# A change to a kernel

A Trainium2 kernel in Tile for eight cores. Each change is traced through the code before it is run; then its result is given, and at the end why.

## The inputs

From the reference program:

~~~python
kernel_name = 'mk_sandwich_d1_jaxref_r2_f2e052'
~~~

The reference program's inputs, by name, type and shape, before any split over the cores:

~~~text
L0_attn_x: bfloat16 [1, 8192, 512]
L0_attn_in_W: bfloat16 [512, 512]
L0_attn_in_b: bfloat16 [512]
L0_attn_log_dt: bfloat16 [512]
L0_attn_C: bfloat16 [512, 32, 2]
L0_attn_log_A_real: bfloat16 [512, 32]
L0_attn_A_imag: bfloat16 [512, 32]
L0_attn_D_skip: bfloat16 [512]
L0_attn_glu_W: bfloat16 [1024, 512]
L0_attn_glu_b: bfloat16 [1024]
L0_attn_out_W: bfloat16 [512, 512]
L0_attn_out_b: bfloat16 [512]
L0_ffn_gate_w1: bfloat16 [512, 512]
L0_ffn_gate_b1: bfloat16 [512]
L0_ffn_gate_w2: bfloat16 [8, 512]
L0_ffn_gate_b2: bfloat16 [8]
L0_ffn_W1: bfloat16 [2048, 512]
L0_ffn_b1: bfloat16 [2048]
L0_ffn_W2: bfloat16 [512, 2048]
L0_ffn_b2: bfloat16 [512]
L0_ffn_TW1: bfloat16 [8, 2048, 512]
L0_ffn_Tb1: bfloat16 [8, 2048]
L0_ffn_TW2: bfloat16 [8, 512, 2048]
L0_ffn_Tb2: bfloat16 [8, 512]
~~~

## The kernel

This version passes the check below. Parts that the changes do not touch are left out, as marked.

~~~python
import math
import concourse.bass as bass
from concourse import mybir
from concourse.libnrt import PhysicalAddress, get_dma_mask_from_physical, logical_to_physical_core_id
AF = mybir.ActivationFunctionType
ALU = mybir.AluOpType
AX = mybir.AxisListType
BF = mybir.dt.bfloat16
F32 = mybir.dt.float32
I32 = mybir.dt.int32
GROUPS = [list(range(8))]
CORES = ("core_a", "core_b", "hbm")
MAGIC = 12582912.0
TWO_PI = 6.283185
EPS = 1e-5
def input_shard_spec():
    return {
        "L0_attn_x": (None, CORES, None),
        "L0_attn_log_dt": (CORES,),
        "L0_attn_in_b": (CORES,),
        "L0_attn_C": (CORES, None, None),
        "L0_attn_log_A_real": (CORES, None),
# ... lines 23 to 29 left out
def kernel(tc, ins, outs):
    nc = tc.nc
    V, S, G, PE, SP = nc.vector, nc.scalar, nc.gpsimd, nc.tensor, nc.sync
    out = outs[0]
    I = {k.replace("L0_", ""): v for k, v in ins.items()}
    with (
        tc.sbuf_pool(name="persist", bufs=1) as pp,
        tc.psum_pool(name="psum", bufs=8) as ps,
        tc.tile_pool(name="dram", bufs=1, space=bass.MemoryType.DRAM) as dp,
    ):
        def bank(name, dt=F32):
            return ps.tile([128, 512] if dt == F32 else [128, 1024], dt, name=name, tag="bank")
        def rsqrt(y, v, t, V=V):
            V.tensor_scalar(t.bitcast(I32), v.bitcast(I32), 1, None, ALU.arith_shift_right)
            V.tensor_scalar(y.bitcast(I32), t.bitcast(I32), -1.0, float(0x5F3759DF), ALU.mult, ALU.add)
            for _ in range(2):
                V.scalar_tensor_tensor(t, y, -0.5, y, ALU.mult, ALU.mult)
                V.tensor_tensor(t, t, v, ALU.mult)
                V.scalar_tensor_tensor(y, t, 1.5, y, ALU.add, ALU.mult)
        def powh(y, v):
            G.tensor_tensor(y, v, mh[:, 0:1].to_broadcast(list(y.shape)), ALU.pow)
        def fill(n):
            fb_ = bank("fill")
            for _ in range(n):
                PE.matmul(fb_[:], idb[:], xt[:, 0], start=True, stop=True)
        mh = pp.tile([128, 1], F32, name="mh")
        G.memset(mh[:], -0.5)
        xt = pp.tile([128, 8, 512], BF, name="xt")
        xn = pp.tile([128, 8, 512], BF, name="xn")
        x1 = pp.tile([128, 8, 512], BF, name="x1")
        xn1T = pp.tile([128, 4, 1024], BF, name="xn1T")
        gluT = pp.tile([128, 4, 1024], BF, name="gluT")
        outT = pp.tile([128, 4, 512], BF, name="outT")
        gw1T = pp.tile([128, 4, 512], BF, name="gw1T")
        mv = pp.tile([128, 8, 2], F32, name="mv")
        idb = pp.tile([128, 128], BF, name="idb")
        rev = pp.tile([128, 128], BF, name="rev")
        nidb = pp.tile([128, 128], BF, name="nidb")
        sel = pp.tile([64, 2, 128], F32, name="sel")
        onesr = pp.tile([128, 128], BF, name="onesr")
        onesf = pp.tile([128, 128], F32, name="onesf")
        e0r = pp.tile([1, 128], BF, name="e0r")
        e0c = pp.tile([128, 1], F32, name="e0c")
        hsg = pp.tile([128, 4, 4], F32, name="hsg")
        gw2T = pp.tile([128, 4, 8], F32, name="gw2T")
        x_src = I["attn_x"][0].rearrange("(j p) f -> p j f", p=128)
        with tc.sbuf_pool(name="conv", bufs=1) as cp:
            T0 = cp.tile([128, 64, 128], BF, name="T0")
            F = cp.tile([128, 32, 128], BF, name="F")
            Pm = cp.tile([128, 32, 2, 3, 32], BF, name="Pm")
            Lm = cp.tile([128, 32, 128], BF, name="Lm")
            Qb = cp.tile([128, 32, 128], BF, name="Qb")
            rot = cp.tile([128, 2, 32, 64], BF, name="rot")
            Rt = cp.tile([128, 32, 64], F32, name="Rt")
            U = cp.tile([128, 8, 2, 4, 64], BF, name="U", tag="U")
            par = cp
            Cb = par.tile([64, 32, 2], BF, name="Cb")
            larb = par.tile([64, 32], BF, name="larb")
            aimb = par.tile([64, 32], BF, name="aimb")
            ldtb = par.tile([64, 1], BF, name="ldtb")
            Dsk = par.tile([1, 64], BF, name="Dsk")
            inb = par.tile([128, 64], BF, name="inb")
# ... lines 92 to 95 left out
            inN = par.tile([128, 4, 512], BF, name="inN", tag="nat", bufs=3)
# ... lines 97 to 101 left out
            ramp = par.tile([128, 128], BF, name="ramp")
            mask = par.tile([128, 32], BF, name="mask")
            G.iota(ramp[0:64], pattern=[[1, 128]], base=0, channel_multiplier=0, allow_small_or_imprecise_dtypes=True)
            G.memset(ramp[64:128], 1.0)
            G.memset(mask[:], 0.0)
# ... lines 107 to 110 left out
            for h in range(2):
                G.affine_select(sel[:, h].rearrange("c (k p) -> c k p", k=4), sel[:, h].rearrange("c (k p) -> c k p", k=4),
                                pattern=[[0, 4], [-2, 32]], compare_op=ALU.not_equal, fill=1.0, base=-h, channel_multiplier=1)
            G.memset(idb[:], 0.0)
            G.affine_select(idb[:], idb[:], pattern=[[-1, 128]], compare_op=ALU.not_equal, fill=1.0, base=0, channel_multiplier=1)
            G.memset(rev[:], 0.0)
            G.affine_select(rev[:], rev[:], pattern=[[1, 128]], compare_op=ALU.not_equal, fill=1.0, base=-127, channel_multiplier=1)
# ... lines 118 to 129 left out
            zer = par.tile([64, 128], BF, name="zer")
# ... lines 131 to 133 left out
            kpad = [dp.tile([16, 256], BF, name=f"kpad{q}") for q in range(4)]
            for q in range(4):
                SP.dma_start(out=kpad[q][:, 0:127], in_=zer[0:16, 0:127])
            def load_nat(rows):
                t = par.tile([128, 4, 512], BF, name="nat", tag="nat", bufs=3)
                SP.dma_start(out=t[:], in_=rows.rearrange("(c p) f -> p c f", p=128))
                return t
            nglu = [load_nat(I["attn_glu_W"][512 * hf:512 * hf + 512, :]) for hf in range(2)]
            nout = load_nat(I["attn_out_W"][:])
            gw2n = par.tile([8, 512], BF, name="gw2n")
            SP.dma_start(out=gw2n[:], in_=I["ffn_gate_w2"][:])
            vb = par.tile([12, 128], BF, name="vb")
            SP.dma_start(out=vb[0:8], in_=I["attn_glu_b"][:].rearrange("(c p) -> c p", p=128))
            SP.dma_start(out=vb[8:12], in_=I["ffn_gate_b1"][:].rearrange("(c p) -> c p", p=128))
            gb2 = pp.tile([128, 8], BF, name="gb2")
            SP.dma_start(out=gb2[:], in_=I["ffn_gate_b2"][:].partition_broadcast(128))
            ob = pp.tile([128, 512], BF, name="ob")
            SP.dma_start(out=ob[:], in_=I["attn_out_b"][:].partition_broadcast(128))
            bcol = pp.tile([128, 12], F32, name="bcol")
# ... lines 153 to 159 left out
            def sm(w=32, n=1):
                _c[0] += 1
                return chn.tile([64, n, w] if n > 1 else [64, w], F32, name=f"sm{_c[0]}")
            def tt(o, a, b, op):
                V.tensor_tensor(o, a, b, op)
# ... lines 165 to 168 left out
            XA = chn.tile([64, 2, 32], F32, name="XA")
            X = chn.tile([64, 5, 2, 32], F32, name="X")
            stats = lnp.tile([128, 8, 6], F32, name="stats")
            rs1 = lnp.tile([128, 3, 8], F32, name="rs1")
            rsx = pp.tile([128, 8], F32, name="rsx")
            inT = lnp.tile([128, 4, 512], BF, name="inT")
            def ln_stats(t):
                V.bn_stats(stats[:, t], xt[:, t])
                V.bn_aggr(mv[:, t], stats[:, t])
            def ln_scale(half):
                h4 = slice(4 * half, 4 * half + 4)
                V.tensor_scalar(rs1[:, 0, h4], mv[:, h4, 1], EPS, None, ALU.add)
                powh(rs1[:, 1, h4], rs1[:, 0, h4])
            side = []
            class Inter:
                def __getattr__(self, n):
                    fn = getattr(V, n)
                    def call(*args, **kw):
                        r = fn(*args, **kw)
                        if side:
                            side.pop(0)()
                        return r
                    return call
            W = Inter()
            def tc_(o, x, y, op):
                W.tensor_tensor(o, x, y, op)
            def later(fn, *args, **kw):
                side.append(lambda: fn(*args, **kw))
            class Later:
                def __getattr__(self, n):
                    return lambda *a_, **k_: later(getattr(V, n), *a_, **k_)
            L = Later()
            def later_stats(t):
                later(V.bn_stats, stats[:, t], xt[:, t])
                later(V.bn_aggr, mv[:, t], stats[:, t])
            def later_scale(half):
                h4 = slice(4 * half, 4 * half + 4)
                later(V.tensor_scalar, rs1[:, 0, h4], mv[:, h4, 1], EPS, None, ALU.add)
                rsqrt(rs1[:, 1, h4], rs1[:, 0, h4], rs1[:, 2, h4], V=L)
# ... lines 208 to 234 left out
            for h in range(2):
                PE.matmul(ra[:, 64 * h:64 * h + 64], sel[:, h], xa, start=True, stop=True)
            for h in range(2):
                PE.matmul(ra[64 * h:64 * h + 64, 128:160], xa, sel[:, h, 0:32], start=True, stop=True)
            isum = chn.tile([128, 2, 4], F32, name="isum")
            for c in range(4):
                ijk = lnp.tile([128, 512], BF, name="ijk", tag="ijk", bufs=2)
                S.activation(ijk[:], inN[:, c], AF.Copy, accum_out=isum[:, 0, c:c + 1])
            lhE = par.tile([64, 128], BF, name="lhE")
            ahi = par.tile([64, 128], BF, name="ahi")
            rr = par.tile([128, 32], F32, name="rr")
# ... lines 246 to 273 left out
            W.tensor_copy(Lc[:, 1], Xc[:, 1])
            def cmul(o, p, qr, qi, conj=False, eng=W):
                eng.tensor_tensor(T1[:], p[:], qr.unsqueeze(1).to_broadcast([64, 2, 32]), ALU.mult)
                eng.tensor_tensor(T2[:], p[:], qi.unsqueeze(1).to_broadcast([64, 2, 32]), ALU.mult)
                eng.tensor_tensor(o[:, 0], T1[:, 0], T2[:, 1], ALU.add if conj else ALU.subtract)
                if conj:
                    eng.tensor_tensor(o[:, 1], T1[:, 1], T2[:, 0], ALU.subtract)
                else:
                    eng.tensor_tensor(o[:, 1], T2[:, 0], T1[:, 1], ALU.add)
            N1, N2, Z = sm(32, 2), sm(32, 2), sm(32, 2)
            cmul(N1, Xc, Lc[:, 0], Lc[:, 1])
            cmul(N2, N1, Cf[:, 0], Cf[:, 1])
            uss = [lnp.tile([128, 8, 4, 64], BF, name="us", tag="us", bufs=2) for _ in range(2)]
            xTs = {}
            def x_flip(t0):
                pt = bank("pt", BF)
                for k, t in enumerate((t0, t0 + 1)):
                    for dc in range(4):
                        PE.transpose(pt[:, (k * 4 + dc) * 128:(k * 4 + dc + 1) * 128], xt[:, t, dc * 128:(dc + 1) * 128], rev[:])
                xTs[t0] = pt
            def x_evac(t0):
                xT = lnp.tile([128, 2, 4, 128], BF, name="xT", tag="xT", bufs=4)
                S.copy(xT[:].rearrange("p a b c -> p (a b c)"), xTs[t0][:])
                xTs[t0] = xT
            def in_proj(t):
                up = bank("up")
                for dc in range(4):
                    PE.matmul(up[:], xTs[t & ~1][:, t & 1, dc], inT[:, dc], start=dc == 0, stop=dc == 3)
                ups[t] = up
            ups = {}
            def in_scale(t):
                S.activation(uss[t // 4][:, :, t % 4, :], ups[t][:].rearrange("p (s c) -> p s c", s=8), AF.Copy, scale=rs1[:, 1, t:t + 1])
            def a2a_u(half):
                dst = U[:, :, half].rearrange("p r j h -> p r (j h)")
                with tc.collective(replica_groups=GROUPS, shared_outs=[U[:]], sems=1) as cc:
                    inc = cc.remote_dma_broadcast_einops(dst, uss[half][:].rearrange("p s j h -> p s (j h)"), remote_sem=cc.sems[0], rearrange="R p S f -> S p R f")
                    cc.wait_inc(cc.sems[0], inc, acquire=[U[:]])
            for half in range(2):
                pt = bank("pt", BF)
                for dd in range(2):
                    for oc in range(4):
                        dc = half * 2 + dd
                        PE.transpose(pt[:, (dd * 4 + oc) * 128:(dd * 4 + oc + 1) * 128], inN[:, oc, dc * 128:(dc + 1) * 128], idb[:])
                S.copy(inT[:, 2 * half:2 * half + 2].rearrange("p a b -> p (a b)"), pt[:])
            x_flip(0)
            x_evac(0)
# ... lines 320 to 322 left out
            def e_table(g):
                ep = bank("ep")
                PE.matmul(ep[:], lhE[:], Lm[0:64, 4 * g:4 * g + 4].rearrange("p a b -> p (a b)"), start=True, stop=True)
                S.activation(F[:, 4 * g:4 * g + 4].rearrange("p a b -> p (a b)"), ep[:], AF.Exp)
            lhs = par.tile([128, 3, 128], BF, name="lhs")
# ... lines 328 to 330 left out
            Gb = par.tile([128, 4, 8, 18], BF, name="Gb")
# ... lines 332 to 335 left out
            def permute_glu(hf):
                npt[hf] = par.tile([128, 4, 512], BF, name=f"np{hf}", tag="np_", bufs=2)
                for oc in range(4):
                    G.tensor_copy(npt[hf][:, oc].rearrange("p (q r k) -> p q r k", q=4, r=8),
                                  nglu[hf][:, oc].rearrange("p (r q k) -> p q r k", r=8, q=4))
# ... lines 341 to 350 left out
            warm = par.tile([1, 1], F32, name="warm")
            sc0 = par.tile([1, 1], F32, name="sc0")
            G.memset(sc0[:], 0.0)
            S.activation(warm[:], sc[0:1, 0, 0:1], AF.Sin)
            cmul(Z, N2, ar2[:], ai2[:], conj=True)
            m2, iz, it, ct = sm(), sm(), sm(), sm()
            tc_(T1[:], Z[:], Z[:], ALU.mult)
# ... lines 358 to 360 left out
            H, HR, HT, SG = sm(32, 3), sm(32, 3), sm(32, 3), sm()
# ... lines 362 to 373 left out
            def tap_weights():
                Dc, Gc, Dm2 = sm(32, 2), sm(32, 2), sm()
                L.tensor_tensor(H[:, 2], m2[:], iz[:], ALU.mult)
                rsqrt(HR[:, 2], H[:, 2], HT[:, 2], V=L)
                L.tensor_tensor(Dm2[:], H[:, 2], ena[:], ALU.mult)
                L.tensor_tensor(Dc[:], H[:, 0:2], Dm2[:].unsqueeze(1).to_broadcast([64, 2, 32]), ALU.mult)
                cmul(Gc, Dc, cosb[:], sinb[:], conj=True, eng=L)
                L.tensor_copy(X[:, 3], Gc[:])
                L.tensor_tensor(H[:, 2], H[:, 2], HR[:, 2], ALU.mult)
                L.tensor_copy(X[:, 4], dup(H[:, 2]))
# ... lines 384 to 391 left out
            def group(i):
                q, k = divmod(i, 4)
                if k < 2:
                    g = 2 * q + k
                    return lhs[:, 0], Lm[:, 4 * g:4 * g + 4].rearrange("p a b -> p (a b)")
                return lhs[:, k - 1], Lm[:, 8 * q:8 * q + 8, 0:64]
            def g_outer(i):
                l, rhs = group(i)
                bk[i] = bank("vp")
                PE.matmul(bk[i][:], l, rhs, start=True, stop=True, skip_group_check=True)
            def g_round(i):
                rb = par.tile([128, 512], BF, name="rb", tag="rb", bufs=3)
                V.tensor_scalar(rb[:], bk[i][:], MAGIC, MAGIC, ALU.add, ALU.subtract)
                PE.matmul(bk[i][:], nidb[:], rb[:], start=False, stop=True, skip_group_check=True)
            def g_sin(i):
                q, k = divmod(i, 4)
                if k < 2:
                    bk[i, "s"] = par.tile([128, 512], BF, name="sn", tag="sn", bufs=3)
                    dst = bk[i, "s"][:]
                else:
                    dst = rot[:, k - 2, 8 * q:8 * q + 8].rearrange("p a b -> p (a b)")
                S.activation(dst, bk[i][:], AF.Sin, scale=TWO_PI)
            def g_mul(i):
                q, k = divmod(i, 4)
                p8 = slice(8 * q, 8 * q + 8)
                if k < 2:
                    fg = F[:, 8 * q + 4 * k:8 * q + 4 * k + 4].rearrange("p a b -> p (a b)")
                    V.tensor_tensor(fg, fg, bk[i, "s"][:], ALU.mult)
                elif k == 3:
                    G.tensor_tensor(rot[:, :, p8], rot[:, :, p8], Dr[:, p8].unsqueeze(1).unsqueeze(3).to_broadcast([128, 2, 8, 64]), ALU.mult)
            tapbk = {}
            def tap_pe(q):
                kp = bank("kp")
                PE.matmul(kp[0:16, 0:128], Dsk[:, 16 * q:16 * q + 16], e0r[:], start=True, stop=False)
                gq = Gb[:, q].rearrange("p k x -> p (k x)")
                for k in range(8):
                    PE.matmul(kp[0:16, 0:128], gq[:, 16 * k:16 * k + 16], F[:, 8 * q + k], start=False, stop=k == 7)
                pt = bank("pt", BF)
                for k in range(8):
                    PE.transpose(pt[:, k * 128:(k + 1) * 128], F[:, 8 * q + k], idb[:])
                tapbk[q] = (pt, kp)
            def tap_out(q):
                kp = tapbk[q][1]
                kT = par.tile([16, 128], BF, name="kT", tag="kT", bufs=2)
                S.copy(kT[:], kp[0:16, 0:128])
                SP.dma_start(out=kpad[q][:, 127:255], in_=kT[:])
                p8 = slice(8 * q, 8 * q + 8)
# ... lines 439 to 445 left out
            def tap_act(q):
                pt, kp = tapbk[q]
                p8 = slice(8 * q, 8 * q + 8)
                src = pt[:].rearrange("p (a h c n) -> p (a h) c n", a=8, h=2, c=2)
                dst = Pm[:, p8].rearrange("p a h c n -> p (a h) c n")
                S.activation(dst[:, :, 0], src[:, :, 1], AF.Copy, scale=-1.0)
                S.copy(dst[:, :, 1], src[:, :, 0])
            def tap_dve(q):
                p8 = slice(8 * q, 8 * q + 8)
                dst = Pm[:, p8].rearrange("p a h c n -> p (a h) c n")
                (V if q in (0, 3) else G).tensor_copy(dst[:, :, 2], dst[:, :, 0])
            Dr = par.tile([128, 32], F32, name="Dr")
            def tap_spread():
                rg = bank("rg")
                for k in range(2):
                    for h in range(2):
                        PE.matmul(rg[64 * h:64 * h + 64, 32 * k:32 * k + 32], X[:, 3 + k].rearrange("p c n -> p (c n)"), sel[:, h, 0:32], start=True, stop=True)
                V.tensor_copy(Gb[0:64, :, :, 0], rg[0:64, 0:32].rearrange("p (q k) -> p q k", q=4))
                V.tensor_copy(Gb[64:128, :, :, 1], rg[64:128, 0:32].rearrange("p (q k) -> p q k", q=4))
                V.tensor_copy(Dr[:], rg[:, 32:64])
            def xs(k0, k1):
                return X[:, k0:k1].rearrange("p k c n -> p k (c n)")
            rp = bank("rp")
            for h in range(2):
                PE.matmul(rp[:, 0:384].rearrange("p (k h x) -> p h k x", k=3, h=2)[:, h], sel[:, h], xs(0, 3), start=True, stop=True)
            in_proj(2)
            hi = par.tile([128, 3, 128], BF, name="hi")
            S.copy(hi[:].rearrange("p k f -> p (k f)"), rp[:, 0:384])
            in_scale(1)
            x_evac(4)
# ... lines 476 to 520 left out
            yT = late.tile([128, 4, 1024], BF, name="yT")
            st = [dict() for _ in range(4)]
            ws = lambda n: late.tile([128, 512], BF, name=n, tag=n, bufs=4 if n[0] == "w" else 2)
            def ublk(h):
                return U[:, :, :, :, h].rearrange("p r a j -> p (r a j)")
            def rots(q):
                return (rot[:, k, 8 * q:8 * q + 8].rearrange("p a b -> p (a b)") for k in range(2))
            def u_bias(q, part=(slice(0, 2),)):
                for a_ in part:
                    uq = U[:, :, a_, :, 16 * q:16 * q + 16].rearrange("p r j h -> p r j h" if q == 0 else "p r a j h -> p (r a j) h")
                    G.tensor_tensor(uq, uq, inb[:, 16 * q:16 * q + 16].unsqueeze(1).to_broadcast([128, 64, 16]) if q else
                                    inb[:, 0:16].unsqueeze(1).unsqueeze(1).to_broadcast([128, 8, 4, 16]), ALU.add)
            def state_in(q):
                sp0, sp1 = bank("sp0"), bank("sp1")
                for k in range(8):
                    pr = 8 * q + k
                    for h2 in range(2):
                        o = slice(64 * h2, 64 * h2 + 64)
                        PE.matmul(sp0[o, 64 * k:64 * k + 64], Pm[:, pr, h2, 1:3].rearrange("p c n -> p (c n)"), ublk(2 * pr + h2), start=True, stop=True)
                        PE.matmul(sp1[o, 64 * k:64 * k + 64], Pm[:, pr, h2, 0:2].rearrange("p c n -> p (c n)"), ublk(2 * pr + h2), start=True, stop=True)
                st[q]["s"] = (sp0, sp1)
            def state_rot(q):
                sp0, sp1 = st[q]["s"]
                t1, t2 = ws("t1"), ws("t2")
                cq, sq = rots(q)
                V.tensor_tensor(t1[:], sp0[:], cq, ALU.mult)
                V.tensor_tensor(t2[:], sp1[:], sq, ALU.mult)
                st[q]["t"] = (t1, t2)
            def scan(q):
                (t1, t2), cq_sq = st[q]["t"], rots(q)
                cq, sq = cq_sq
                z, w1, w2 = ws("z"), ws("w1"), ws("w2")
                V.tensor_tensor(t1[:], t1[:], t2[:], ALU.add)
                V.tensor_tensor_scan(z[:], Rt[:, 8 * q:8 * q + 8].rearrange("p a b -> p (a b)"), t1[:], 0.0, ALU.mult, ALU.add)
                V.tensor_tensor(w1[:], z[:], cq, ALU.mult)
                V.tensor_tensor(w2[:], z[:], sq, ALU.mult)
                st[q]["w"] = (w1, w2)
            def near(q):
                yp = [bank("yp0"), bank("yp1")]
                for k in range(8):
                    for h2 in range(2):
                        h = 2 * (8 * q + k) + h2
                        PE.matmul(yp[h2][:, 64 * k:64 * k + 64], T0[:, h], ublk(h), start=k == 0, stop=False, skip_group_check=True)
                st[q]["y"] = yp
            def far(q):
                yp, (w1, w2) = st[q]["y"], st[q]["w"]
                for k in range(8):
                    pr = 8 * q + k
                    for h2 in range(2):
                        o = slice(64 * h2, 64 * h2 + 64)
                        PE.matmul(yp[h2][:, 64 * k + 1:64 * k + 64], F[o, pr], w1[o, 64 * k:64 * k + 63], start=False, stop=False, skip_group_check=True)
                        PE.matmul(yp[h2][:, 64 * k + 1:64 * k + 64], Qb[o, pr], w2[o, 64 * k:64 * k + 63], start=False, stop=True, skip_group_check=True)
                ys = late.tile([128, 8, 8, 16], BF, name="ys", tag="ys", bufs=2)
                for h2 in range(2):
                    dst = ys[:].rearrange("p s j (k h) -> p h k s j", h=2)[:, h2]
                    S.activation(dst, yp[h2][:].rearrange("p (k s j) -> p k s j", k=8, s=8), AF.Gelu)
                yr = late.tile([128, 8, 8, 16], BF, name="yr", tag="yr", bufs=2)
# ... lines 578 to 582 left out
            def collect(q):
                yl = late.tile([128, 8, 8, 16], BF, name="yl", tag="yl", bufs=2)
                for i, (j0, j1) in enumerate(((0, 4), (4, 8)) if q == 3 else ((0, 8),)):
                    pt = bank("pt", BF)
                    V.tensor_copy(yl[:, j0:j1], st[q]["r"][:].rearrange("p r j k -> p j r k")[:, j0:j1])
                    for j in range(j0, j1):
                        PE.transpose(pt[:, j * 128:(j + 1) * 128], yl[:, j].rearrange("p r k -> p (r k)"), idb[:])
                    src, dst = pt[:, 128 * j0:128 * j1], yT[:, q, 128 * j0:128 * j1]
                    last["yT"] = V.tensor_copy(dst, src) if q == 1 or i else S.copy(dst, src)
            def prep_glu(hf, q2_):
                pt = bank("pt", BF)
                for dq in range(2):
                    q = 2 * q2_ + dq
                    for oc in range(4):
                        PE.transpose(pt[:, (dq * 4 + oc) * 128:(dq * 4 + oc + 1) * 128], npt[hf][:, oc, 128 * q:128 * q + 128], idb[:])
                S.copy(gluT[:, 2 * q2_:2 * q2_ + 2, 512 * hf:512 * hf + 512], pt[:].rearrange("p (a b) -> p a b", a=2))
            def prep_out():
                osum = late.tile([128, 8], F32, name="osum")
                for half in range(2):
                    pt = bank("pt", BF)
                    for k in range(2):
                        for dblk in range(4):
                            oc = 2 * half + k
                            PE.transpose(pt[:, (k * 4 + dblk) * 128:(k * 4 + dblk + 1) * 128], nout[:, dblk, oc * 128:(oc + 1) * 128], idb[:])
                    for k in range(2):
                        oc = 2 * half + k
                        S.activation(outT[:, oc], pt[:, 512 * k:512 * k + 512], AF.Copy, accum_out=osum[:, oc:oc + 1])
                last["osum"] = osum
            def center_out():
                osum = last["osum"]
                V.tensor_scalar(osum[:, 4:8], osum[:, 0:4], 1.0 / 512, None, ALU.mult)
                for oc in range(4):
                    V.tensor_scalar(outT[:, oc], outT[:, oc], osum[:, 4 + oc:5 + oc], None, ALU.subtract)
            ngw = load_nat(I["ffn_gate_w1"][:])
            def prep_gate():
                for half in range(2):
                    pt = bank("pt", BF)
                    for k in range(2):
                        for oc in range(4):
                            dc = 2 * half + k
                            PE.transpose(pt[:, (k * 4 + oc) * 128:(k * 4 + oc + 1) * 128], ngw[:, oc, dc * 128:(dc + 1) * 128], idb[:])
                    last["gw", half] = pt
            def gate_evac():
                for half in range(2):
                    V.tensor_copy(gw1T[:, 2 * half:2 * half + 2].rearrange("p a b -> p (a b)"), last["gw", half][:])
            def prep_bias():
                pt = bank("pt", BF)
                for oc in range(4):
                    PE.transpose(pt[:, oc * 8:oc * 8 + 8], gw2n[:, oc * 128:(oc + 1) * 128], idb[0:8, 0:8])
                PE.transpose(pt[:, 32:44], vb[:], idb[0:12, 0:12])
                V.tensor_copy(gw2T[:].rearrange("p a b -> p (a b)"), pt[:, 0:32])
                V.tensor_copy(bcol[:], pt[:, 32:44])
# ... lines 635 to 657 left out
                        u_bias(q + 1)
                    tap_act(q)
                if 0 <= q - 1 < 4:
                    state_in(q - 1)
                if 0 <= q - 2 < 4:
                    scan(q - 2)
                if q == 0:
                    for k in range(4, 8):
                        g_outer(k)
                    for k in range(4, 6):
                        g_round(k)
                        g_sin(k)
                if q < 4:
                    tap_dve(q)
                if 0 <= q - 1 < 4:
                    state_rot(q - 1)
                if 0 < q < 3:
                    g_outer(i + 4)
                    g_outer(i + 5)
                    g_outer(i + 6)
                    g_outer(i + 7)
                if 0 < q < 4:
                    prep_glu((q - 1) // 2, (q - 1) % 2)
                if q == 5:
                    break
                if q >= 3:
                    near(q - 3)
                    far(q - 3)
            near(2)
            far(2)
            prep_out()
            near(3)
            far(3)
            prep_bias()
            S.activation(warm[:], sc0[:], AF.Sigmoid)
            collect(0)
            collect(1)
            center_out()
            prep_glu(1, 1)
            collect(2)
            prep_gate()
            fill(2)
            collect(3)
            gate_evac()
            vT = cp.tile([128, 4, 1024], BF, name="vT", tag="U")
            def glu(th_, oc):
                ts_ = slice(512 * th_, 512 * th_ + 512)
                zg, za = bank("zg"), bank("za")
                for q in range(4):
                    PE.matmul(zg[:], gluT[:, q, 512 + 128 * oc:640 + 128 * oc], yT[:, q, ts_], start=q == 0, stop=q == 3)
                for q in range(4):
                    PE.matmul(za[:], gluT[:, q, 128 * oc:128 * oc + 128], yT[:, q, ts_], start=q == 0, stop=q == 3)
                sg_ = late.tile([128, 512], BF, name="sg_", tag="z", bufs=2)
                S.activation(sg_[:], zg[:], AF.Sigmoid, bias=bcol[:, 4 + oc:5 + oc])
                V.scalar_tensor_tensor(vT[:, oc, ts_], za[:], bcol[:, oc:oc + 1], sg_[:], ALU.add, ALU.mult)
            ss = late.tile([128, 8, 8], F32, name="ss")
            zrow = pp.tile([128, 1], F32, name="zrow")
            V.memset(zrow[:], 0.0)
            rps = {}
            def out_mm(t0):
                for t in (t0, t0 + 1):
                    r = bank("r")
                    rps[t] = r
                    PE.matmul(r[:], idb[:], xn[:, t], start=True, stop=False)
                    for oc in range(4):
                        PE.matmul(r[:], vT[:, oc, 128 * t:128 * t + 128], outT[:, oc], start=False, stop=oc == 3)
                    jk = late.tile([128, 512], BF, name="jk", tag="t1", bufs=2)
                    S.activation(jk[:], r[:], AF.Square, accum_out=ss[:, 0, t:t + 1])
            def out_cov(t):
                jv = late.tile([128, 512], BF, name="jv", tag="t2", bufs=2)
                V.scalar_tensor_tensor(jv[:], rps[t][:], 2.0 / 512, xt[:, t], ALU.mult, ALU.mult, accum_out=ss[:, 1, t:t + 1])
            def cols(t0):
                return (ss[:, i, t0:t0 + 2] for i in range(8))
            def ln_a(t0):
                so, sx, vo, r1, tm, v2, r2, u = cols(t0)
                V.tensor_scalar(vo, so, 1.0 / 512, EPS, ALU.mult, ALU.add)
                powh(r1, vo)
            def ln_b(t0):
                so, sx, vo, r1, tm, v2, r2, u = cols(t0)
                V.scalar_tensor_tensor(u, so, 1.0 / 512, r1, ALU.mult, ALU.mult)
                V.tensor_tensor(u, u, sx, ALU.add)
                V.tensor_tensor(u, u, r1, ALU.mult)
                V.scalar_tensor_tensor(v2, u, EPS, mv[:, t0:t0 + 2, 1], ALU.add, ALU.add)
                V.tensor_scalar(v2, v2, EPS, None, ALU.max)
                powh(r2, v2)
            def ln_c(t0, part=(0, 1)):
                if 0 in part:
                    rps[-t0 - 1] = late.tile([128, 2, 512], BF, name="xq", tag="ys", bufs=2)
                xq = rps[-t0 - 1]
                for k in part:
                    t = t0 + k
                    V.scalar_tensor_tensor(x1[:, t], rps[t][:], ss[:, 3, t:t + 1], xt[:, t], ALU.mult, ALU.add)
                    V.tensor_scalar(xq[:, k], x1[:, t], mv[:, t, 0:1], ss[:, 6, t:t + 1], ALU.subtract, ALU.mult)
            def out_ln(t0):
                out_cov(t0)
                out_cov(t0 + 1)
                ln_a(t0)
                ln_b(t0)
                ln_c(t0)
            def flip(t0, apart=False):
                xq = rps[-t0 - 1]
                pt = bank("pt", BF)
                for k in range(2):
                    for dc in range(4):
                        PE.transpose(pt[:, dc * 256 + k * 128:dc * 256 + k * 128 + 128], xq[:, k, dc * 128:(dc + 1) * 128], idb[:])
                    if apart:
                        S.copy(xn1T[:, :, 128 * (t0 + k):128 * (t0 + k) + 128], pt[:].rearrange("p (a b) -> p a b", a=4)[:, :, 128 * k:128 * k + 128])
                if not apart:
                    S.copy(xn1T[:, :, 128 * t0:128 * t0 + 256], pt[:].rearrange("p (a b) -> p a b", a=4))
            def gate(t0, split=False):
                for oc in range(4):
                    hp = bank("hp")
                    for dc in range(4):
                        PE.matmul(hp[:, 0:256], gw1T[:, dc, 128 * oc:128 * oc + 128], xn1T[:, dc, 128 * t0:128 * t0 + 256], start=dc == 0, stop=dc == 3)
                    jk = late.tile([128, 512], BF, name="jk", tag="t1", bufs=2)
                    if split and oc % 2:
                        V.scalar_tensor_tensor(jk[:, 0:256], hp[:, 0:256], bcol[:, 8 + oc:9 + oc], zrow[:].to_broadcast([128, 256]), ALU.add, ALU.max,
                                               accum_out=hsg[:, oc, t0 // 2:t0 // 2 + 1])
                        continue
                    S.activation(jk[:, 0:256], hp[:, 0:256], AF.Relu, bias=bcol[:, 8 + oc:9 + oc], accum_out=hsg[:, oc, t0 // 2:t0 // 2 + 1])
            obs = late.tile([128, 2], F32, name="obs")
            V.tensor_reduce(obs[:, 0:1], ob[:], AX.X, ALU.add)
            V.tensor_scalar(obs[:, 1:2], obs[:, 0:1], 1.0 / 512, None, ALU.mult)
            V.tensor_scalar(ob[:], ob[:], obs[:, 1:2], None, ALU.subtract)
            for t in range(8):
                V.tensor_scalar(xn[:, t], xt[:, t], mv[:, t, 0:1], rsx[:, t:t + 1], ALU.subtract, ALU.mult)
                G.tensor_tensor(xn[:, t], xn[:, t], ob[:], ALU.add)
            gps = {}
            def gate_sum(gi):
                if gi == 0:
                    gps["gp"] = bank("gp")
                for oc in range(4):
                    PE.matmul(gps["gp"][:, 0:8], hsg[:, oc, gi:gi + 1].to_broadcast([128, 128]), gw2T[:, oc], start=gi + oc == 0, stop=gi + oc == 6,
                              skip_group_check=True)
            glu(0, 0)
            for oc in range(1, 4):
                glu(0, oc)
            glu(1, 0)
            out_mm(0)
            out_ln(0)
            out_mm(2)
            glu(1, 1)
            flip(0)
            out_ln(2)
            glu(1, 2)
            glu(1, 3)
            flip(2)
            out_mm(4)
            out_cov(4)
            out_cov(5)
            ln_a(4)
            out_mm(6)
            out_cov(6)
            ln_b(4)
            out_cov(7)
            ln_a(6)
            ln_c(4, (0,))
            ln_b(6)
            ln_c(4, (1,))
            gate(0)
            gate(2)
            flip(4)
            ln_c(6)
            gate(4)
            for gi in range(2):
                gate_sum(gi)
            flip(6, apart=True)
            gate_sum(2)
            gate(6, split=True)
            ms_cm.__exit__(None, None, None)
            late_cm.__exit__(None, None, None)
        with tc.sbuf_pool(name="ffn", bufs=1, reuse_waits="tile") as fp:
            def after(send):
                tc.add_manual_dep(send.ins, last["yT"].ins.name, mybir.DependencyInfo(mybir.DependencyClass.Sync, mybir.DependencyReason.DATA),
                                  reason="bulk weight loads follow the last activation exchange")
            tw1 = fp.tile([128, 9, 2, 512], BF, name="tw1", tag="tw1")
            tw2 = fp.tile([128, 9, 4, 256], BF, name="tw2", tag="tw2")
            after(SP.dma_start(out=tw1[:, 8], in_=I["ffn_W1"][:].rearrange("(k p) h -> p k h", p=128)))
            after(SP.dma_start(out=tw2[:, 8], in_=I["ffn_W2"][:].rearrange("(c p) f -> p c f", p=128)))
            after(SP.dma_start(out=tw1[:, 0:8].rearrange("p e k h -> p (e k) h"), in_=I["ffn_TW1"][:].rearrange("e (k p) h -> p (e k) h", p=128)))
            after(SP.dma_start(out=tw2[:, 0:8].rearrange("p e c f -> p (e c) f"), in_=I["ffn_TW2"][:].rearrange("e (c p) f -> p (e c) f", p=128)))
            tb1 = fp.tile([9, 2048], BF, name="tb1")
            tb2 = fp.tile([128, 512], BF, name="tb2")
            G.memset(tb2[:], 0.0)
            epsc = fp.tile([128, 1], F32, name="epsc")
            G.memset(epsc[:], EPS)
            SP.dma_start(out=tb1[0:8], in_=I["ffn_Tb1"][:])
            SP.dma_start(out=tb1[8:9], in_=I["ffn_b1"][:].unsqueeze(0))
            SP.dma_start(out=tb2[0:8], in_=I["ffn_Tb2"][:])
            SP.dma_start(out=tb2[8:9], in_=I["ffn_b2"][:].unsqueeze(0))
            ms2_cm = tc.manual_schedule(engines={mybir.EngineType.PE, mybir.EngineType.DVE})
            ms2_cm.__enter__()
            mps = {}
            def chunk(i, e, hc):
                return tw1[:, e, i, 128 * hc:128 * hc + 128] if i < 2 else tw2[:, e, hc, 128 * (i - 2):128 * (i - 2) + 128]
            def base_merge(i):
                mps[i] = bank("mp")
                for hc in range(4):
                    PE.matmul(mps[i][:, 128 * hc:128 * hc + 128], chunk(i, 8, hc), idb[:], start=hc == 0, stop=False, skip_group_check=True)
            def merge(i):
                for e in range(8):
                    for hc in range(4):
                        PE.matmul(mps[i][:, 128 * hc:128 * hc + 128], chunk(i, e, hc), gd[:, e], start=False, stop=e == 7, skip_group_check=True)
                return mps[i]
            base_merge(0)
            base_merge(1)
            gate_sum(3)
            gp = gps["gp"]
            base_merge(2)
            base_merge(3)
            fill(5)
            gs = fp.tile([128, 8], F32, name="gs")
            V.tensor_copy(gs[:], gp[:, 0:8])
            gr = fp.tile([128, 8, 8], F32, name="gr")
            with tc.collective(replica_groups=GROUPS, shared_outs=[gr[:]], sems=1) as cc:
                inc = cc.remote_dma_broadcast_einops(gr[:], gs[:], remote_sem=cc.sems[0], repeat="R p f -> S p R f")
                cc.wait_inc(cc.sems[0], inc, acquire=[gr[:]])
            gx = fp.tile([128, 9], F32, name="gx")
            V.tensor_reduce(gx[:, 0:8], gr[:].rearrange("p r e -> p e r"), AX.X, ALU.add)
            V.scalar_tensor_tensor(gx[:, 0:8], gx[:, 0:8], 1.0 / 8192, gb2[:], ALU.mult, ALU.add)
            V.memset(gx[:, 8:9], 1.0)
            gd = fp.tile([128, 8, 128], BF, name="gd")
            for e in range(8):
                V.tensor_scalar(gd[:, e], idb[:], gx[:, e:e + 1], None, ALU.mult)
            m1 = [fp.tile([128, 8, 4, 128], BF, name=f"m1_{k}", tag=f"m1_{k}") for k in range(2)]
            m2_ = [fp.tile([128, 8, 512], BF, name=f"m2_{k}") for k in range(2)]
            def gather(dst, src):
                with tc.collective(replica_groups=GROUPS, shared_outs=[dst], sems=1) as cc:
                    inc = cc.remote_dma_broadcast_einops(dst, src, remote_sem=cc.sems[0], repeat="R p f -> S p R f")
                    cc.wait_inc(cc.sems[0], inc, acquire=[dst])
            for k in range(2):
                mp = merge(k)
                ms = fp.tile([128, 512], BF, name="ms", tag="ms", bufs=4)
                V.tensor_copy(ms[:], mp[:])
                gather(m1[k][:].rearrange("p r a b -> p r (a b)"), ms[:])
            gtp = bank("gtp")
            PE.matmul(gtp[0:9, 0:1], gx[:], e0c[:], start=True, stop=True)
            gcol = fp.tile([9, 1], BF, name="gcol")
            grep = fp.tile([128, 128], BF, name="grep")
            G.memset(grep[:], 0.0)
            V.tensor_copy(gcol[:], gtp[0:9, 0:1])
            V.tensor_copy(grep[0:9], gtp[0:9, 0:1].to_broadcast([9, 128]))
            bp = bank("bp")
            for k in range(2):
                for R in range(8):
                    f0 = 256 * R + 128 * k
                    PE.matmul(bp[:, 8 * k + R:8 * k + R + 1], tb1[:, f0:f0 + 128], gcol[:], start=True, stop=True)
            mb1 = fp.tile([128, 16], F32, name="mb1")
            V.tensor_copy(mb1[:], bp[:, 0:16])
            msum = fp.tile([128, 4], F32, name="msum")
            for k in range(2):
                mp = merge(2 + k)
                mf = fp.tile([128, 512], F32, name="mf", tag="mf", bufs=2)
                S.activation(mf[:], mp[:], AF.Copy, accum_out=msum[:, k:k + 1])
                V.tensor_scalar(msum[:, 2 + k:3 + k], msum[:, k:k + 1], 1.0 / 512, None, ALU.mult)
                ms = fp.tile([128, 512], BF, name="ms", tag="ms", bufs=4)
                V.tensor_scalar(ms[:], mf[:], msum[:, 2 + k:3 + k], None, ALU.subtract)
                gather(m2_[k][:], ms[:])
            tbs = fp.tile([9, 2], F32, name="tbs")
            V.tensor_reduce(tbs[:, 0:1], tb2[0:9], AX.X, ALU.add)
            V.tensor_scalar(tbs[:, 1:2], tbs[:, 0:1], 1.0 / 512, None, ALU.mult)
            V.tensor_scalar(tb2[0:9], tb2[0:9], tbs[:, 1:2], None, ALU.subtract)
            uT = fp.tile([128, 16, 1024], BF, name="uT")
            for k in range(2):
                for R in range(8):
                    for th_ in range(2):
                        fps = bank("fps")
                        for hc in range(4):
                            PE.matmul(fps[:], m1[k][:, R, hc], xn1T[:, hc, 512 * th_:512 * th_ + 512], start=hc == 0, stop=hc == 3)
                        S.activation(uT[:, 8 * k + R, 512 * th_:512 * th_ + 512], fps[:], AF.Gelu_apprx_tanh, bias=mb1[:, 8 * k + R:8 * k + R + 1])
            bps = bank("bps")
            PE.matmul(bps[:], grep[:], tb2[:], start=True, stop=True)
            bb2 = fp.tile([128, 512], F32, name="bb2")
            V.tensor_copy(bb2[:], bps[:])
            fs = fp.tile([128, 4, 8], F32, name="fs")
            fo_t = []
            o_dst = out[0].rearrange("(r t p) f -> t p r f", r=8, p=128)
            for t in range(8):
                op_ = bank("op")
                if t == 7:
                    PE.matmul(op_[:], grep[:], tb2[:], start=True, stop=False)
                for c in range(16):
                    PE.matmul(op_[:], uT[:, c, 128 * t:128 * t + 128], m2_[c // 8][:, c % 8], start=c == 0 and t < 7, stop=c == 15)
                if t < 7:
                    ov = fp.tile([128, 512], F32, name="ov", tag="ov", bufs=2)
                    V.tensor_tensor(ov[:], op_[:], bb2[:], ALU.add)
                    op_ = ov
                jk = fp.tile([128, 512], BF, name="jk2", tag="jk2", bufs=2)
                S.activation(jk[:], op_[:], AF.Square, accum_out=fs[:, 0, t:t + 1])
                S.activation(fs[:, 2, t:t + 1], fs[:, 0, t:t + 1], AF.Sqrt, scale=1.0 / 512, bias=epsc[:, 0:1])
                V.reciprocal(fs[:, 1, t:t + 1], fs[:, 2, t:t + 1])
                fo = fp.tile([128, 512], BF, name=f"fo{t}")
                V.scalar_tensor_tensor(fo[:], op_[:], fs[:, 1, t:t + 1], x1[:, t], ALU.mult, ALU.add)
                fo_t.append(fo)
            ms2_cm.__exit__(None, None, None)
            fga = fp.tile([128, 9, 2, 512], BF, name="fga", tag="tw1")
            fgb = fp.tile([128, 9, 4, 256], BF, name="fgb", tag="tw2")
            fgc = [fp.tile([128, 8, 4, 128], BF, name=f"fgc{k}", tag=f"m1_{k}") for k in range(2)]
            fgd = fp.tile([128, 2, 8, 512], BF, name="fgd")
            va = fga[:].rearrange("p a b c -> p (a b) c")
            vb_ = fgb[:].rearrange("p a (b c) d -> p (a b) (c d)", c=2)
            fg = [fgd[:, 0], fgd[:, 1], va[:, 0:8], va[:, 8:16], vb_[:, 0:8], vb_[:, 8:16],
                  fgc[0][:].rearrange("p a b c -> p a (b c)"), fgc[1][:].rearrange("p a b c -> p a (b c)")]
            ENG = [mybir.EngineType.Pool, mybir.EngineType.SP]
            with tc.collective(replica_groups=GROUPS, shared_outs=[fga[:], fgb[:], fgc[0][:], fgc[1][:], fgd[:]], sems=8) as cc:
                for arm in tc.SwitchCoreId(ENG, n=256):
                    me, node = arm.pa, arm.node_id_4
                    base = arm.logical - arm.logical % 8
                    phys = [logical_to_physical_core_id(base + r, node) for r in range(8)]
                    to = PhysicalAddress.from_phys(phys[0], node_id=node)
                    rank = arm.logical % 8
                    for t in range(8):
                        cc.remote_dma(fg[t][:, rank], fo_t[t][:], remote_sem=cc.sems[t], pid=to.pnc, routing_id=to.rid,
                                      dma_engine_mask=get_dma_mask_from_physical(phys[rank], phys[0]))
                    if rank == 0:
                        total = sum(get_dma_mask_from_physical(p, phys[0]).bit_count() for p in phys)
                        for t in range(8):
                            cc.wait_inc(cc.sems[t], total, acquire=[fg[t]])
                            SP.dma_start(out=o_dst[t], in_=fg[t])
~~~

## The check

Each version is built for the chip and then run in the instruction-level simulator with its race detector on. The run must end, and the outputs must be finite and agree with the reference within bounds. A version can fail by a data race, a semaphore race, a deadlock, NaN or inf, wrong values, a read of memory that it has not written, or a refusal by the build. The simulator fills memory that was never written with NaN and refuses most reads of bytes that still belong to an earlier tile. Tile gives a tile its slot at its first write; tiles of one tag take their slots in the order in which the code first writes them, while other ready work may be reordered; a deadlock over slots is found when the kernel is built.

## Change 1, to the kernel above

~~~diff
--- before.py
+++ after.py
@@ -754,18 +754,17 @@
                 ln_a(t0)
                 ln_b(t0)
                 ln_c(t0)
-            def flip(t0, apart=False):
+            def flip(t0, part=None):
                 xq = rps[-t0 - 1]
                 pt = bank("pt", BF)
-                for k in range(2):
+                ks = (0, 1) if part is None else (part,)
+                for k in ks:
                     for dc in range(4):
                         PE.transpose(pt[:, dc * 256 + k * 128:dc * 256 + k * 128 + 128], xq[:, k, dc * 128:(dc + 1) * 128], idb[:])
-                    if apart:
-                        S.copy(xn1T[:, :, 128 * (t0 + k):128 * (t0 + k) + 128], pt[:].rearrange("p (a b) -> p a b", a=4)[:, :, 128 * k:128 * k + 128])
-                if not apart:
-                    S.copy(xn1T[:, :, 128 * t0:128 * t0 + 256], pt[:].rearrange("p (a b) -> p a b", a=4))
-            def gate(t0, split=False):
-                for oc in range(4):
+                w0, w1 = 128 * ks[0], 128 * ks[-1] + 128
+                S.copy(xn1T[:, :, 128 * t0 + w0:128 * t0 + w1], pt[:].rearrange("p (a b) -> p a b", a=4)[:, :, w0:w1])
+            def gate(t0, split=False, ocs=range(4)):
+                for oc in ocs:
                     hp = bank("hp")
                     for dc in range(4):
                         PE.matmul(hp[:, 0:256], gw1T[:, dc, 128 * oc:128 * oc + 128], xn1T[:, dc, 128 * t0:128 * t0 + 256], start=dc == 0, stop=dc == 3)
@@ -818,12 +817,14 @@
             gate(2)
             flip(4)
             ln_c(6)
-            gate(4)
-            for gi in range(2):
-                gate_sum(gi)
-            flip(6, apart=True)
+            flip(6, 0)
+            gate(4, True, (0, 1))
+            flip(6, 1)
+            gate(4, True, (2, 3))
+            gate_sum(0)
+            gate(6, True)
+            gate_sum(1)
             gate_sum(2)
-            gate(6, split=True)
             ms_cm.__exit__(None, None, None)
             late_cm.__exit__(None, None, None)
         with tc.sbuf_pool(name="ffn", bufs=1, reuse_waits="tile") as fp:
@@ -864,7 +865,6 @@
             gate_sum(3)
             gp = gps["gp"]
             base_merge(2)
-            base_merge(3)
             fill(5)
             gs = fp.tile([128, 8], F32, name="gs")
             V.tensor_copy(gs[:], gp[:, 0:8])
@@ -881,6 +881,7 @@
                 V.tensor_scalar(gd[:, e], idb[:], gx[:, e:e + 1], None, ALU.mult)
             m1 = [fp.tile([128, 8, 4, 128], BF, name=f"m1_{k}", tag=f"m1_{k}") for k in range(2)]
             m2_ = [fp.tile([128, 8, 512], BF, name=f"m2_{k}") for k in range(2)]
+            G.memset(m2_[1][:, 0, 0:2], 0.0)
             def gather(dst, src):
                 with tc.collective(replica_groups=GROUPS, shared_outs=[dst], sems=1) as cc:
                     inc = cc.remote_dma_broadcast_einops(dst, src, remote_sem=cc.sems[0], repeat="R p f -> S p R f")
@@ -905,14 +906,23 @@
             mb1 = fp.tile([128, 16], F32, name="mb1")
             V.tensor_copy(mb1[:], bp[:, 0:16])
             msum = fp.tile([128, 4], F32, name="msum")
-            for k in range(2):
-                mp = merge(2 + k)
+            def center_w2(k, mp):
                 mf = fp.tile([128, 512], F32, name="mf", tag="mf", bufs=2)
                 S.activation(mf[:], mp[:], AF.Copy, accum_out=msum[:, k:k + 1])
                 V.tensor_scalar(msum[:, 2 + k:3 + k], msum[:, k:k + 1], 1.0 / 512, None, ALU.mult)
                 ms = fp.tile([128, 512], BF, name="ms", tag="ms", bufs=4)
                 V.tensor_scalar(ms[:], mf[:], msum[:, 2 + k:3 + k], None, ALU.subtract)
                 gather(m2_[k][:], ms[:])
+            center_w2(0, merge(2))
+            acc = fp.tile([128, 4, 128], F32, name="acc", tag="mf", bufs=2)
+            accb = fp.tile([128, 4, 128], BF, name="accb", tag="ms", bufs=4)
+            for e in range(8):
+                V.scalar_tensor_tensor(accb[:] if e == 7 else acc[:], tw2[:, e, :, 128:256], gx[:, e:e + 1], acc[:] if e else tw2[:, 8, :, 128:256], ALU.mult, ALU.add)
+            def flip_w2():
+                mp = bank("mp")
+                for hc in range(4):
+                    PE.matmul(mp[:, 128 * hc:128 * hc + 128], accb[:, hc], idb[:], start=hc == 0, stop=hc == 3, skip_group_check=True)
+                center_w2(1, mp)
             tbs = fp.tile([9, 2], F32, name="tbs")
             V.tensor_reduce(tbs[:, 0:1], tb2[0:9], AX.X, ALU.add)
             V.tensor_scalar(tbs[:, 1:2], tbs[:, 0:1], 1.0 / 512, None, ALU.mult)
@@ -925,6 +935,8 @@
                         for hc in range(4):
                             PE.matmul(fps[:], m1[k][:, R, hc], xn1T[:, hc, 512 * th_:512 * th_ + 512], start=hc == 0, stop=hc == 3)
                         S.activation(uT[:, 8 * k + R, 512 * th_:512 * th_ + 512], fps[:], AF.Gelu_apprx_tanh, bias=mb1[:, 8 * k + R:8 * k + R + 1])
+                if (k, R) == (0, 6):
+                    flip_w2()
             bps = bank("bps")
             PE.matmul(bps[:], grep[:], tb2[:], start=True, stop=True)
             bb2 = fp.tile([128, 512], F32, name="bb2")
~~~

### Trace

1. The diff, hunk by hunk.
 - `flip(t0, part=None)`: bank `pt`, `xn1T` columns; with a part, only one 128-column half per `dc`.
 - `gate(..., ocs=range(4))`: a subset of `oc`; `hp` banks, `jk` in tag `t1`, `hsg`.
 - Tail order: `flip(6, 0)`, `gate(4, True, (0, 1))`, `flip(6, 1)`, `gate(4, True, (2, 3))`, `gate_sum(0)`, `gate(6, True)`, `gate_sum(1)`, `gate_sum(2)`.
 - `base_merge(3)` removed: one PSUM bank less held.
 - `G.memset(m2_[1][:, 0, 0:2], 0.0)` added.
 - `center_w2`, `acc` (tag `mf`), `accb` (tag `ms`), eight DVE instructions.
 - `flip_w2` called at `(k, R) == (0, 6)`: one `mp` bank, then the second `m2_` gather.

2. `flip`. For `part=None`, `ks=(0, 1)`, `w0=0`, `w1=256`: the copy goes to columns 128·t0 to 128·t0+256, as before. For `flip(6, 0)`, transposes write `pt` columns dc·256 to dc·256+127, and the copy reads `[:, :, 0:128]` of the four-way split, the same columns; destination 768:896. For `flip(6, 1)`, columns dc·256+128 to +255 are written and read; destination 896:1024. Could the new `pt` be read where it was never written? Each call takes its own bank and reads only its half, so no. `xq = rps[-7]` is set by `ln_c(6)`, which runs with both parts ahead of either call.

3. `gate(4)` reads `xn1T` columns 512:768, written by `flip(4)`. Its two calls cover oc 0,1 and 2,3, so `hsg[:, 0:4, 2]` is fully written. Odd `oc` now takes the DVE branch: PSUM input `hp`, scalar `bcol`, SBUF input `zrow` broadcast to 256, `accum_out` fp32. That is one PSUM tensor input, which the Trainium skill's PSUM page permits (at most one for a VectorE instruction). `zrow` is cleared by `V.memset(zrow[:], 0.0)` earlier. `jk` alternates ACT, DVE, ACT, DVE over the two `t1` slots; each is only a discard output.

4. Could the new PE/DVE order lock? PE: transposes of k=0, gate(4) oc 0,1, transposes of k=1, gate(4) oc 2,3, gp, gate(6). DVE: `ln_c(6)` for k=0 and 1, then gate(4) oc 1, oc 3, then gate(6) oc 1, oc 3. `ln_c(6)` needs `r` banks 6 and 7, already summed by `out_mm(6)`, and `ss` from `ln_b(6)`; it needs nothing from the later PE work. Its `xq` is the fourth of tag `ys` in this tail (0, 2, 4, 6), reusing the slot of `xq(2)`, which `flip(2)` consumed well before. Banks `hp` and `pt` are each freed by one evacuation. `gp` is held from `gate_sum(0)`, leaving seven others to rotate. Every dependency points backward in the code.

5. `gate_sum`. `start=gi + oc == 0` is true only at gi=0, oc=0; calls still go 0, 1, 2, then 3 later, and `stop` is at gi=3, oc=3. `gp` is a bank to itself, so no other `first_mm` clears its bits while `gate(6)` intervenes. `gate_sum(1)` reads `hsg[:, :, 1]` from `gate(2)`; `gate_sum(2)` reads column 2, complete by step 3.

6. Removal of `base_merge(3)`. Who still reads `mps[3]`? The old loop's `merge(2 + k)` with k=1 is gone; only `merge(0)`, `merge(1)` and `merge(2)` remain. Held banks at `fill(5)` are gp, mp0, mp1, mp2 and fill: five of eight.

7. The replacement arithmetic. Old: `chunk(3, e, hc)` is `tw2[:, e, hc, 128:256]`, used as lhsT against `gd[:, e]`, giving chunk.T scaled by g_e; every partition of `gx` holds the same eight values, because `gp` used a broadcast lhsT. New, e=0: acc = tw2[0]·g0 + tw2[8]; e=3: acc = tw2[3]·g3 + acc; e=7: accb = tw2[7]·g7 + acc. `acc` is written at e=0 before its first read at e=1. All shapes are [128, 4, 128]. `gx[:, e:e+1]` is an fp32 [P,1] scalar. Inputs are in SBUF starting at partition 0, so the differing-quadrant hazard on the Vector page cannot arise. Then `accb[:, hc]` as lhsT against `idb` gives accb.T into 128 columns per hc: the same layout as the old `mps[3]`. The change in rounding is one bf16 rounding of the merged weight, while g is no longer rounded to bf16 for this half.

8. `flip_w2` flags: start only at hc=0. The PSUM page states that `first_mm` clears the bits of the whole 2 KiB bank on the written quadrants, and a later matmul without it overwrites where the bit is clear. So hc=1 to 3 overwrite columns 128:512, and all 512 columns are valid for `S.activation(mf[:], mp[:], ...)`. Does the lack of a stop at hc=0 to 2 matter? `last_mm` has no observable effect on that same account.

9. Tags. `mf`, 2 slots of 2048 B: mf(0), acc (4·128·4 = 2048 B), mf(1). mf(1) takes the slot of mf(0), whose last reader is the DVE subtract in `center_w2(0)`, ahead of the acc chain on DVE. `ms`, 4 slots of 1024 B: ms0, ms1, ms2, accb (4·128·2 = 1024 B), then a fifth, which waits for ms0. ms0 is read by the first `gather` into `m1[0]`, whose data the k=0 `fps` matmuls preceding `flip_w2` already need. Peers signal readiness for `m1[0]` without depending on this core's later DVE work, so the wait ends. There is no growth in space.

10. Order around `flip_w2`. PE: fps for R=0 to 6, then four matmuls needing accb, then R=7. DVE: `center_w2(0)`, acc chain, tbs operations, then `center_w2(1)`. The acc chain waits on ACT's mf(0), which waits on `merge(2)`, earlier on PE. Later `mp` is freed by ACT's copy; it needs only PE and the mf slot. No cycle appears. `m2_[1]` is read only by `op_` matmuls with c ≥ 8, all after `uT`.

11. The memset of `m2_[1]`. It gives that tile its slot before `uT`. Could a peer's remote write meet it? `gather(m2_[1][:], ms[:])` names the whole tile in `shared_outs=[dst]`, so the collective follows the local write as an access to the same tile, and peers wait for its ready signal. The gather then rewrites all eight rank rows, so the zeros do not survive. GpSimd writes SBUF here, which is allowed.

12. `fgb` reuses tag `tw2`; the tile's new readers are the DVE chain, and Tile's release depends on all accessors. `fgc` and `fga` keep their former release points.

13. Weighing: no failure follows from any hunk. The riskiest access is the early memset against remote writes into `m2_[1]`, closed by `shared_outs=[dst]`; next is the fifth `ms` tile, closed by the earlier gather's completion. The forecast is a pass.

Verdict before the run: it passes the check (chance of passing: 87 in 100).

### Result

The version read memory that it had not written, or went out of bounds.

~~~text
concourse.bass_interp.WorkerFailure: Worker process crashed during simulation: 1 (exit code 1), 2 (exit code 1), 3 (exit code 1), 4 (exit code 1), 5 (exit code 1), 6 (exit code 1), 7 (exit code 1), 8 (exit code 1)
Worker 1 raised RuntimeError: Attempt to read data for sbuf tensor m2_1_1942 (id: 246) accessed memory that's potentially conflicting with
- Rt_131 (line 83, id: 31)
- vT_1444 (line 702, id: 186)
(The other workers' errors are in this exception's `raised`, and on stderr.)
~~~

## Trying a fix

The message refuses a read of `m2_1_1942`: its bytes still belong to `Rt_131` (line 83) and `vT_1444` (line 702), both tiles of the closed pool `conv`. The added line `G.memset(m2_[1][:, 0, 0:2], 0.0)` is now that tile's first write. It fixes the slot early but covers 2 of 4096 bf16 elements, 4 of 8192 bytes in each partition. The later `gather(m2_[1][:], ms[:])` fills the tile through peers' sends, no longer as its first write; the likely effect is that the remaining 8188 bytes are never taken from the earlier tiles. `m2_[0]`, first written by a whole-tile gather, is not named. The repair must take all bytes locally before the gather. Widening the memset does so and keeps the early slot, which deleting it would lose. No other printed line places a gathered tile by a partial write.

~~~diff
--- before.py
+++ after.py
@@ -882,5 +882,5 @@
             m1 = [fp.tile([128, 8, 4, 128], BF, name=f"m1_{k}", tag=f"m1_{k}") for k in range(2)]
             m2_ = [fp.tile([128, 8, 512], BF, name=f"m2_{k}") for k in range(2)]
-            G.memset(m2_[1][:, 0, 0:2], 0.0)
+            G.memset(m2_[1][:], 0.0)
             def gather(dst, src):
                 with tc.collective(replica_groups=GROUPS, shared_outs=[dst], sems=1) as cc:
~~~

The memset now writes all 8192 bytes per partition after the last uses of the earlier tiles there, so the later matmuls read bytes owned by `m2_[1]`. Slot sizes do not change. The collective names the same whole tile in `shared_outs`, so peers' sends should still follow the memset. The remaining risks are a fault in the late gather or the shared `mf` and `ms` tags that this crash hid; their order holds on recount, so a pass is likely. Chance of passing: 86 in 100.

The patched version gave wrong values.

~~~text
AssertionError: relative error 3.397599e-01 > 2e-2
assert 0.3397598587060274 < 0.02
~~~

### A second try, on top of the first

The first try's cause was wrong: the widened memset only turned an unreadable tile into a readable one full of zeros. The relative error 0.3397598587 against 0.02 fits that. The added `if (k, R) == (0, 6):` stands at 16 spaces, the indentation of `for R in range(8):`, so it is in the body of `for k` and runs after the R loop has ended. There R is 7; the pairs tested are (0, 7) and (1, 7), and `flip_w2()` is never called. So `center_w2(1, mp)` and the gather into `m2_[1]` never happen, while the `op_` matmuls with c from 8 to 15 read it. Steps 10 and 11 of the trace assumed the call. The repair must put the test inside the R loop, after the `th_` loop, which calls it once, after R = 6, as the change intended.

~~~diff
--- before.py
+++ after.py
@@ -936,6 +936,6 @@
                             PE.matmul(fps[:], m1[k][:, R, hc], xn1T[:, hc, 512 * th_:512 * th_ + 512], start=hc == 0, stop=hc == 3)
                         S.activation(uT[:, 8 * k + R, 512 * th_:512 * th_ + 512], fps[:], AF.Gelu_apprx_tanh, bias=mb1[:, 8 * k + R:8 * k + R + 1])
-                if (k, R) == (0, 6):
-                    flip_w2()
+                    if (k, R) == (0, 6):
+                        flip_w2()
             bps = bank("bps")
             PE.matmul(bps[:], grep[:], tb2[:], start=True, stop=True)
~~~

With the call made once, the merged second half of W2 is centred and gathered before the matmuls that read it, which explains both messages. The wide memset stays and precedes the peers' writes through `shared_outs`. New risks are the first real use of the late gather, the fifth `ms` tile that waits for the first send, and one more `mp` bank. Each waits only on earlier work, and the layout of `accb` matches the old merge, so a pass is likely. Chance of passing: 91 in 100.

The patched version passed the check.

The pass bears out that the uncalled `flip_w2()` was the fault, and the patch cures it; the patched version was not run on a chip. Every part of the change stays. The first try's wide memset stays too, but no run shows that the moved call needs it. The first try's "The later `gather(m2_[1][:], ms[:])` fills the tile through peers' sends" is false: in that version this gather was never issued. It was not issued in the first try's version either, so "The repair must take all bytes locally before the gather" and the order of peers' sends after the memset had nothing to rest on.

## Why change 1 failed

The deciding rule comes from the code and the first message: for most reads, a plain matmul's among them, the bytes of a tile that are read must have been written to that tile before. Before the change, the loop with `merge(2 + k)` issued both gathers unconditionally, ahead of the `op_` matmuls. The change put the second one behind a test that never held, and left a memset of two elements per partition as the tile's only write.

That memset is also why the tile had a slot at all, since Tile gives a tile its slot at its first write. A chip would be harmed too (not run): the matmuls would multiply leftover bytes as half of the merged second weight.

The trace in hindsight. Step 10 went wrong: "PE: fps for R=0 to 6, then four matmuls needing accb, then R=7." It took the condition's meaning from its numbers and never ran the loop at the printed indentation. Step 1 had already written "`flip_w2` called at `(k, R) == (0, 6)`". Step 10's DVE order, which ends "then `center_w2(1)`", is false for the same reason.

Other statements fall with it. Step 11's "The gather then rewrites all eight rank rows, so the zeros do not survive" is false, because that gather is never issued; its account of the collective that follows the memset and of peers that wait for its ready signal falls too. Step 9's mf(1) and fifth `ms` tile never exist, and the copy that step 8 protects never runs. Step 7's arithmetic for `accb` holds, but in the failing version nothing reads `accb`; the patched version does read it, and its values passed.

Step 11 should also have asked what else writes a tile of which the memset covers two elements. Step 13 ranked that memset as a race risk when it was the tile's only write, and its "no failure follows from any hunk" is false.

To carry over. When a change defers work to a call guarded by loop indices, evaluate the guard at its printed indentation for every value the variables hold there. Then confirm that every byte that a reader takes from the call's outputs is written before it. Where the reader needs computed values, do not count a placeholder memset as that write, whether it covers a few elements or the whole tile: a full one only turns a refused read into wrong values.
